# A change to a kernel

A Trainium2 kernel in raw Bass. Each change is traced through the code before it is run; then its result is given, and at the end why.

## The inputs

From the reference program:

~~~python
kernel_name = 'mk_adaln_attn_ffn_d1_seqx_r4_553b1d'
~~~

The reference program's inputs, by name, type and shape:

~~~text
x: float32 [8, 512, 256]
cond_1024: float32 [8, 256]
L0_cond_Wx: float32 [256, 256]
L0_cond_Wh: float32 [256, 256]
L0_cond_b: float32 [256]
L0_attn_A_log: float32 [64]
L0_attn_D: float32 [256]
L0_attn_C_re: float32 [256, 64]
L0_attn_C_im: float32 [256, 64]
L0_attn_log_dt: float32 [256]
L0_cond2_W_f: float32 [256, 256]
L0_cond2_b_f: float32 [256]
L0_cond2_W_i: float32 [256, 256]
L0_cond2_b_i: float32 [256]
L0_cond2_W_h: float32 [256, 256]
L0_cond2_b_h: float32 [256]
L0_ffn_router_w: float32 [256, 16]
L0_ffn_router_b: float32 [16]
L0_ffn_w_gate: float32 [16, 256, 352]
L0_ffn_w_up: float32 [16, 256, 352]
L0_ffn_w_down: float32 [16, 352, 256]
L0_ffn_sw_gate: float32 [256, 352]
L0_ffn_sw_up: float32 [256, 352]
L0_ffn_sw_down: float32 [352, 256]
~~~

## The kernel

This version passes the check below. Parts that the changes do not touch are left out, as marked.

~~~python
from contextlib import ExitStack
import concourse.bass as bass
from concourse import mybir
F32 = mybir.dt.float32
I32 = mybir.dt.int32
BF16 = mybir.dt.bfloat16
F32R = mybir.dt.float32r
ACT = mybir.ActivationFunctionType
ALU = mybir.AluOpType
AX = mybir.AxisListType
P = 128
B, S, D = 8, 512, 256
C = D // P
TB = S // P
R = B * TB
Q = 32
J = P // Q
W = D // J
G = 8
NST = 64
NH = NST // Q
NG = D // J
# ... lines 23 to 25 left out
IT = S // G // 2
# ... lines 27 to 29 left out
NE, K = 16, 2
# ... lines 31 to 33 left out
DX = D + 2
XG = 2 * CT * DX
XGP = -(-XG // 8) * 8
EW = 2 * C * F + 3 * D
N = B * S
PIECES = NE
EPS = 1e-8
WARM = 8
GR = 2 * TB
NGR = R // GR
TURNS = [[(0, t, 6, t) for t in range(4)], [(1, t, 7, t) for t in range(4)], [(c, 4, 6, c) for c in range(2)]]
EARLY = 4
AHEAD = EARLY - 1
def build(nc, x_tok, x_steps, h0_rec, h0_gate, wx_d, wh_d, b_rec_d, a_bc_d, a_q_d, dt_bc_d, dt_q_d, c_q_d, d_k_d,
          gate_w, gate_b, router_w, router_b, sh_gate, sh_up, sh_down, ex_gate, ex_up, ex_down,
          ident_d, consts_d, iota_t_d, tri_d, resets_d, iota_e_d, rows_to_d, out):
    k_pad = nc.dram_tensor("k_pad", [D, 2 * P], F32).ap()
    slots_in = nc.dram_tensor("slots_in", [NE * CAP, DX], F32).ap()
    with ExitStack() as ctx:
        def sb(name, shape, dt=F32):
            return ctx.enter_context(nc.sbuf_tensor(name, shape, dt))
# ... lines 55 to 61 stand in the diff
        a_q = sb("a_q", [P, NH])
        dt_bc = sb("dt_bc", [P, NG, J])
        dt_q = sb("dt_q", [P, NG + KG])
        c_q = sb("c_q", [P, NG, NH])
        d_k = sb("d_k", [P, IT])
        dta_q = sb("dta_q", [P, NG + KG, NH])
        lam = sb("lam", [P, NG, NH])
        gb = sb("gb", [P, 3, C])
        rw = sb("rw", [P, C, Q])
        rb = sb("rb", [P, NE])
        ident = sb("ident", [P, P])
        consts = sb("consts", [P, 8])
        iota_t = sb("iota_t", [P, P])
        tri = sb("tri", [P, 2, P])
        resets = sb("resets", [P, NE, GR + 1])
        iota_e = sb("iota_e", [P, NE])
        zero = sb("zero", [P, 512])
        sw_hi = sb("sw_hi", [P, EW], F32R)
        spare = sb("spare", [P, 512])
        rows_to = sb("rows_to", [P, R + CT])
# ... lines 82 to 89 stand in the diff
        gw = shared.enter_context(nc.sbuf_tensor("gw", [P, 3, C, D], F32))
        big = shared.enter_context(nc.sbuf_tensor("big", [P, R * D], F32))
        uT = big[:, :].rearrange("p (k t b) -> p k t b", k=C, b=B)
        hidT = big[:, :].rearrange("p (c r t) -> p c r t", c=C, t=P)
# ... lines 94 to 100 stand in the diff
        arena = shared.enter_context(nc.sbuf_tensor("arena", [P, 11776], F32))
        def part(at, shape):
            n = 1
            for s in shape:
                n *= s
            v = arena[:, at:at + n]
            if len(shape) == 2:
                return v.rearrange("p (a b) -> p a b", a=shape[0])
            if len(shape) == 3:
                return v.rearrange("p (a b c) -> p a b c", a=shape[0], b=shape[1])
            if len(shape) == 4:
                return v.rearrange("p (a b c d) -> p a b c d", a=shape[0], b=shape[1], c=shape[2])
            return v
        pw = part(4096, [2, CG * J, NST])
        qx = part(6144, [2, CG * NH, P])
        ust = part(8192, [2, CG, J, R])
        stt = part(9216, [2, CG * NH, R])
        xc = part(9728, [2, CG * NH, R])
        ysb = part(10240, [2, CG, P])
        kqx = part(10240, [KG * NH, P])
        ctmp = part(11264, [CG * NH, B])
        cblk = part(11328, [KG, NH, J])
        ksb = part(11392, [P])
        gbuf = part(0, [2 * C, 4, 512])
        scratch = [tok[:, (R - GR) * DX:]] * (NGR - 1) + [arena[:, 4096:8192]]
# ... lines 126 to 134 left out
        ssil = (part(8192, [512]), spare[:])
        gate_raw = [[in_mid(0), in_mid(512), in_mid(1024)], [in_mid(1536), in_mid(2048), in_mid(2560)],
                    [in_mid(3072), in_mid(3584), wx[:].rearrange("p c d -> p (c d)")]]
        up_raw = [[in_mid(4096), in_mid(4608), in_mid(5120)], [in_mid(5632), in_mid(6144), in_mid(6656)],
                  [in_mid(7168), in_mid(7680), wh[:].rearrange("p c d -> p (c d)")]]
# ... lines 140 to 148 left out
        def place(name, shape, dt=F32R):
            return taken.enter_context(nc.sbuf_tensor(name, shape, dt))
        OLD = 5 * C * D
        place("in_front", [P, OLD + R * D + R * DX], F32)
        ring = place("ring", [P, NSLOT * CG * J * P], F32)
        taken.close()
        taken = ExitStack()
        tiles = [ring[:, n * CG * J * P:(n + 1) * CG * J * P].rearrange("p (g j t) -> p g j t", g=CG, j=J) for n in range(NSLOT)]
        pairs = [ring[:, n * CG * J * P:(n + 2) * CG * J * P].rearrange("p (z g n) -> p z g n", z=2, g=CG) for n in range(0, NSLOT, 2)]
        sw_lo = place("sw_lo", [P, EW])
        place("weights_rest", [P, OLD - EW + R * D + R * DX + 2584], F32)
# ... lines 160 to 163 left out
        place("mid_end", [P, R * D - 6424 - 3 * 512], F32)
# ... lines 165 to 177 left out
        place("big_rest", [P, R * D - 9 * CAP - EW], F32)
# ... lines 179 to 184 left out
        place("mid_rest", [P, R * D - XGP - 2 * C * CAP], F32)
# ... lines 186 to 195 left out
        down_of = lambda w: w[:, 2 * C * F:EW].rearrange("p (f d) -> p f d", f=3)
        swg, swu, swd = gate_of(sw), up_of(sw), down_of(sw)
        ps = ctx.enter_context(nc.psum_tensor("ps", [P, 8, 512], F32))
        names = """s_first s_const s_x s_ps0 s_zero s_dtm s_dta s_lam s_kq s_kqe s_kc s_kmm s_kev s_xdone s_hist
            s_utr s_uev s_uea s_ust s_pa s_pe s_qe s_tmm s_st s_xc s_qmm s_y s_ytr s_x1 s_c s_out
            s_x1tr s_x1ev s_fmm s_cmm s_fi s_sa s_ic s_ln s_dif s_ex s_hid s_htr s_hev s_hadd s_lg s_z s_e s_cnt s_rank s_idx s_wt
            s_sw s_swhi s_swlo s_gu s_shhi s_shlo s_sahi s_salo s_smm s_ssil s_sact s_sdn s_sacc s_sc s_zf
            s_blank s_rows s_dest s_xtr s_xhi s_xev s_whg s_wlg s_whd s_wld s_emm s_esil s_eact s_ehi s_elo s_edn s_eev""".split()
        sems = {n: sem(n) for n in names}
        (s_first, s_const, s_x, s_ps0, s_zero, s_dtm, s_dta, s_lam, s_kq, s_kqe, s_kc, s_kmm, s_kev, s_xdone, s_hist,
         s_utr, s_uev, s_uea, s_ust, s_pa, s_pe, s_qe, s_tmm, s_st, s_xc, s_qmm, s_y, s_ytr, s_x1, s_c, s_out,
         s_x1tr, s_x1ev, s_fmm, s_cmm, s_fi, s_sa, s_ic, s_ln, s_dif, s_ex, s_hid, s_htr, s_hev, s_hadd, s_lg, s_z, s_e, s_cnt, s_rank, s_idx, s_wt,
         s_sw, s_swhi, s_swlo, s_gu, s_shhi, s_shlo, s_sahi, s_salo, s_smm, s_ssil, s_sact, s_sdn, s_sacc, s_sc, s_zf,
         s_blank, s_rows, s_dest, s_xtr, s_xhi, s_xev, s_whg, s_wlg, s_whd, s_wld, s_emm, s_esil, s_eact, s_ehi, s_elo, s_edn, s_eev) = [sems[n] for n in names]
        s_xs = [sem("s_xs0"), sem("s_xs1")]
# ... lines 211 to 219 stand in the diff
        s_ewg = [sem("s_ewg0"), sem("s_ewg1")]
# ... lines 221 to 231 stand in the diff
        def gate_bank(t, q):
            return (2 * t) % 6 + q if q < 2 else 2 + t
        def shared_banks(nf):
# ... lines 235 to 242 stand in the diff
                engine.wait_ge(s_utr, n + 1)
                for j in range(J):
                    last = copy(u_tok[:, Q * k:Q * k + Q, j, :].rearrange("p g (b t) -> p g b t", t=TB)[:, :, 4 * bq:4 * bq + 4, tb],
                                ps[:, 2 + n % 4, :].rearrange("p (b j g) -> p j g b", b=4, j=J)[:, j])
                last.then_inc(done, 1)
        @block.sync
        def _(sp):
            sp.dma_start(xst[:, 0], x_steps[0]).then_inc(s_xs[0], 16)
            for dst, src in first:
                sp.dma_start(dst[:], src).then_inc(s_first, 16)
            for dst, src in state:
                sp.dma_start(dst[:], src).then_inc(s_state, 16)
            sp.dma_start(xst[:, 1], x_steps[1]).then_inc(s_xs[1], 16)
            sp.wait_ge(s_zero, 1)
            sp.dma_start(k_pad[:, 0:P].rearrange("(c p) t -> p c t", p=P), zero[:, 0:C * P].rearrange("p (c t) -> p c t", c=C)).then_inc(s_kst, 16)
            sp.wait_ge(s_kst, 16)
            kv = k_pad[:, P:2 * P].rearrange("(c q j) t -> j c q t", c=J, j=KG)
            def ahead(i, z):
                sp.wait_ge(s_xdone, 2 * i + z + 1)
                sp.dma_start(xst[:, z], x_steps[bass.ds(2 * i + 2 + z, 1)].rearrange("o p k t b -> (o p) k t b")).then_inc(s_xs[z], 16)
            def kernel_home(i):
                sp.wait_ge(s_kev, i + 1)
                for j in range(KG):
                    sp.dma_start(kv[j, :, bass.ds(i, 1)].rearrange("c q t -> (c q) t"), ksb[Q * j:Q * j + J]).then_inc(s_kst, 16)
# ... lines 267 to 274 left out
            for dst, src in late:
# ... lines 276 to 278 left out
            kt = bass.AP(k_pad.tensor, 1, [[1, P], [2 * P * NG, J], [2 * P, NG], [1, P]])
# ... lines 280 to 283 left out
            for n, pair in enumerate(pairs):
                at = PIECES + 1 + CG * n
                with sp.Fori(at, at + CG) as i:
                    for z in range(2):
                        ahead(i, z)
                        sp.dma_start(pair[:, z, bass.ds(i - at, 1)].rearrange("p o (j t) -> p (o j) t", j=J),
# ... lines 290 to 339 left out
        def _(pool):
            pool.memset(zero[:], 0.0).then_inc(s_zero, 1)
            pool.memset(blank, 0.0).then_inc(s_rows, 1)
            def kernel_args(i):
                d = dta_q[:, bass.ds(KG * i, KG), :].rearrange("p g h -> p (g h)")
                pool.tensor_tensor(kqx, d.unsqueeze(2).to_broadcast([P, KG * NH, P]), iota_t[:].unsqueeze(1).to_broadcast([P, KG * NH, P]), ALU.mult).then_inc(s_kq, 1)
            def power_args(s):
                pool.tensor_tensor(pw[:, s % 2], dt_bc[:, CG * s:CG * s + CG, :].rearrange("p g j -> p (g j)").unsqueeze(2).to_broadcast([P, CG * J, NST]),
                                   a_bc[:].unsqueeze(1).to_broadcast([P, CG * J, NST]), ALU.mult).then_inc(s_pa, 1)
            pool.wait_ge(s_const, LOADED)
            pool.wait_ge(s_rows, 1)
            pool.tensor_copy(blank[:, :, D], rows_to[:, R:R + CT]).then_inc(s_blank, 1)
            pool.wait_ge(s_dta, 1)
            kernel_args(0)
            pool.wait_ge(s_dtm, 4)
            for s in range(2):
# ... lines 356 to 362 stand in the diff
                pool.tensor_tensor(uT[:, :, bass.ds(i * (-2 * G) + (S - G - G * half), G), :], group, zeros, ALU.add).then_inc(s_hist, 1)
            with pool.Fori(0, IT) as i:
                keep(i, 0)
                pool.wait_ge(s_zero, 1)
                pool.wait_ge(s_kmm, i + 1)
                kernel_args(i + 1)
                keep(i, 1)
            for s in range(2, NCH):
                pool.wait_ge(s_zero, 1)
                pool.wait_ge(s_xc, s - 1)
                power_args(s)
            pool.wait_ge(s_zf, 16 * NE)
            for g in range(NGR):
                rows = slice(GR * g, GR * (g + 1))
                pool.wait_ge(s_hev, 4 * g + 4)
                pool.wait_ge(s_wt, g + 1)
                pool.tensor_copy(hid_tok[:, rows, D], rows_to[:, rows])
                for k in range(K):
                    if k >= 1:
                        pool.wait_ge(s_sc, 16 * GR * (K * g + k))
                    pool.tensor_copy(hid_tok[:, rows, D + 1], wt[:, k, rows]).then_inc(s_rows, 1)
# ... lines 384 to 387 left out
            def rows_of(i, z):
# ... lines 389 to 392 left out
                pool.tensor_copy(share[:, z], xg[:, z, :, D + 1])
                pool.tensor_copy(dest[:, z], xg[:, z, :, D]).then_inc(s_dest, 1)
            def results_home(i, z):
# ... lines 396 to 398 left out
                for t in range(CT):
                    pool.wait_ge(s_eev, 10 * i + 5 * z + t + 1)
                    pool.wait_ge(s_zero, 1)
                    pool.indirect_dma_start(out=out[:, :], out_offset=bass.IndirectOffsetOnAxis(ap=dest[:, z, t:t + 1], axis=0),
                                            in_=yo[:, z, t], in_offset=None, bounds_check=N + CAP - 1, oob_is_err=True, compute_op=ALU.add).then_inc(s_yst[z], 16)
# ... lines 404 to 407 left out
                if e >= 1:
                    results_home((e - 1) // 2, (e - 1) % 2)
            results_home(NE // 2 - 1, 1)
        @block.tensor
        def _(pe):
            pe.wait_ge(s_zero, 1)
            zero16 = zero[:].bitcast(BF16)
            def keep_up(columns):
                nc.tensor.matmul(ps[:, 6, 0:columns], zero16[:, 0:P], zero16[:, 0:columns], start=True, stop=True)
            def kernel_sums(piece):
                half, h = piece // NH, piece % NH
                at = slice(half * P // 2, (half + 1) * P // 2)
                for j in range(KG):
                    last = nc.tensor.matmul(ps[Q * j:Q * j + J, 4, at], cblk[:, j, h], kqx[:, NH * j + h, at], start=piece == 0, stop=h == NH - 1,
                                            skip_group_check=True, tile_position=(0, Q * j))
# ... lines 423 to 462 stand in the diff
                        last = inputs_summed(1 - bank, t - 1)
                        if t == 2 * C:
                            last.then_inc(s_xdone, 1)
                    if t in (0, 5, 6, 7) and not 11 <= n < 11 + 2 * NH:
                        keep_up(256)
                    if 11 <= n < 11 + 2 * NH:
                        if n == 11:
                            pe.wait_ge(s_ps0, 1)
                            pe.wait_ge(s_kqe, i + 1)
                            pe.wait_ge(s_kc, i + 1)
                        kernel_sums(n - 11)
            pe.wait_ge(s_state, STATE_LOADED)
            with pe.Fori(0, IT) as i:
                for bank in range(2):
                    steps(i, bank)
            pe.wait_ge(s_hist, 2 * IT + 2)
            pe.wait_ge(s_kev, IT)
            pe.wait_ge(s_late, LATE)
            n = 0
            for tb in range(TB):
                for k in range(C):
                    for bq in range(2):
                        if n >= 4:
                            pe.wait_ge((s_uev, s_uea)[n % 2], (n - 4) // 2 + 1)
                        for b in range(4):
                            last = nc.tensor.transpose(ps[:, 2 + n % 4, b * P:(b + 1) * P], uT[:, k, S - (tb + 1) * P:S - tb * P, 4 * bq + b], ident[:])
                        last.then_inc(s_utr, 1)
                        n += 1
            def own_block(s, slot, use, first):
# ... lines 492 to 495 left out
                for g in range(CG):
                    if not first and g % 2 == 0:
                        pe.wait_ge(s_y, 2 * s - 3 + g // 2)
                    o = (g % 2) * (P + NST)
                    for j in range(J):
                        nc.tensor.matmul(ps[Q * j:Q * j + Q, 2 * z + g // 2, o:o + P], ust[:, z, g, j], tiles[slot][:, g, j],
                                         start=g % 2 == 0, stop=False, skip_group_check=True, tile_position=(0, Q * j))
                    for j in range(J):
                        last = nc.tensor.matmul(ps[Q * j:Q * j + Q, 2 * z + g // 2, o + P:o + P + NST], ust[:, z, g, j], pw[:, z, J * g + j],
                                                start=False, stop=False, skip_group_check=True, tile_position=(0, Q * j))
                last.then_inc(s_tmm, 1)
            def carried(s, z):
                pe.wait_ge(s_ps0, 1)
                pe.wait_ge(s_xc, s + 1)
                pe.wait_ge(s_qe, s + 1)
                for g in range(CG):
                    o = (g % 2) * (P + NST)
                    for h in range(NH):
                        for j in range(J):
                            last = nc.tensor.matmul(ps[Q * j:Q * j + Q, 2 * z + g // 2, o:o + P], xc[Q * j:Q * j + Q, z, NH * g + h], qx[Q * j:Q * j + Q, z, NH * g + h],
                                                    start=False, stop=True, skip_group_check=True, tile_position=(Q * j, Q * j))
                    if g % 2 == 1:
                        last.then_inc(s_qmm, 1)
            def by_time(s, z):
                pe.wait_ge(s_y, 2 * s + 2)
                pe.wait_ge(s_x1, s + 1)
                for g in range(CG):
                    last = nc.tensor.transpose(ps[:, 4 + z, g * P:(g + 1) * P], ysb[:, z, g], ident[:])
# ... lines 524 to 542 left out
            def x1_turned(b):
                for c in range(C):
# ... lines 545 to 548 left out
                    for tb in range(TB):
                        last = nc.tensor.transpose(ps[:, 6 + c, tb * P:(tb + 1) * P], xtok[:, 4 * b + tb, c * P:(c + 1) * P], ident[:])
                    last.then_inc(s_x1tr, 1)
            def hid_turned(b):
                pe.wait_ge(s_hid, 2 * b + 2)
                for c in range(C):
# ... lines 555 to 562 left out
                    for tb in range(TB):
                        last = nc.tensor.transpose(ps[:, 6 + c, tb * P:(tb + 1) * P], hidT[:, c, 4 * b + tb, :], ident[:])
                    last.then_inc(s_htr, 1)
            def logits(g):
# ... lines 567 to 571 left out
                for c in range(C):
                    for j in range(J):
                        last = nc.tensor.matmul(ps[Q * j:Q * j + Q, 6, 0:GR * Q].rearrange("p (r q) -> p r q", q=Q), rw[:, c],
                                                hidT[:, c, GR * g:GR * g + GR, Q * j:Q * j + Q], start=c == 0, stop=c == C - 1,
                                                skip_group_check=True, tile_position=(0, Q * j))
                last.then_inc(s_lg, 1)
            def ranks(g):
                pe.wait_ge(s_cnt, g + 1)
                pe.wait_ge(s_hev, 4 * g + 4)
                for h in range(2):
                    last = nc.tensor.matmul(ps[:, 7, h * GR * NE:(h + 1) * GR * NE], tri[:, h], rt[g][:, 9], start=True, stop=True)
                last.then_inc(s_rank, 1)
            def gate_sum(n, q):
                b, z = n // C, n % C
                for c in range(C):
                    last = nc.tensor.matmul(ps[:, gate_bank(n % NT, q), :], gw[:, q, c, z * P:(z + 1) * P], x1T[:, c, 4 * b:4 * b + 4, :].rearrange("p r t -> p (r t)"), start=c == 0, stop=c == C - 1)
# ... lines 588 to 608 left out
            def shared_gate_up(b, f):
# ... lines 610 to 629 left out
                for of, bank in zip((gate_of, up_of), shared_banks(3 * b + f)):
                    for c in range(C):
                        parts = ((sw_hi, sh_hi), (sw_hi, sh_lo), (sw_lo, sh_hi)) if b >= EARLY else ((sw, None),)
                        for p, (w, h) in enumerate(parts):
                            v = h[b % 2][:, c] if h else hidT[:, c, 4 * b:4 * b + 4, :].rearrange("p r t -> p (r t)")
                            last = nc.tensor.matmul(ps[0:fw, bank, :], of(w)[:, c, f0:f0 + fw], v, start=c == 0 and p == 0, stop=c == C - 1 and p == len(parts) - 1)
                last.then_inc(s_smm, 1)
            def inputs_turned(i, z, units):
                pe.wait_ge(s_xg[z], 16 * i + 16)
                for u in units:
                    if u == 2:
                        pe.wait_ge(s_xev, 6 * i + 3 * z + 1)
                    for c, t, bank, at in TURNS[u]:
                        last = nc.tensor.transpose(ps[:, bank, at * P:(at + 1) * P], xg[:, z, t, c * P:(c + 1) * P], ident[:])
                    last.then_inc(s_xtr, 1)
            def shared_down(b, turn=None):
# ... lines 646 to 654 left out
                for tb in range(TB):
                    if turn is not None and tb == 2:
                        inputs_turned(*turn, (2,))
                    for f, (f0, fw) in enumerate(FT):
                        for p, (a, w) in enumerate(parts):
                            last = nc.tensor.matmul(ps[:, 4 + tb // 2, (tb % 2) * D:(tb % 2 + 1) * D], a[0:fw, f, tb * P:(tb + 1) * P], down_of(w)[0:fw, f],
# ... lines 661 to 702 left out
            def gate_up(i, z, first, units=range(6)):
                pe.wait_ge(s_xev, 6 * i + 3 * z + 3)
                pe.wait_ge(s_wlg, 2 * i + z + 1)
                for m in units:
                    hf, f = m // 3, m % 3
                    f0, fw = FT[f]
                    if first and m < 2:
# ... lines 710 to 718 left out
            def down(i, z, first, turn=None):
                pe.wait_ge(s_wld, 2 * i + z + 1)
                for t in range(CT):
                    pe.wait_ge(s_elo, 12 * i + 6 * z + (3 if (t + 1) * P <= HALF else 6))
                    if not (first and t < 2):
# ... lines 724 to 726 left out
                    for f, (f0, fw) in enumerate(FT):
                        for p, (a, w) in enumerate(((eact_hi[z], ew_hi[:, z]), (eact_hi[z], ew_lo[z]), (eact_lo[z], ew_hi[:, z]))):
                            last = nc.tensor.matmul(ps[:, 4 + (z + t) % 2, 0:D], a[0:fw, f, t * P:(t + 1) * P], down_of(w)[0:fw, f], start=f == 0 and p == 0, stop=f == 2 and p == 2)
                    last.then_inc(s_edn, 1)
                    if turn is not None and t == 2:
                        inputs_turned(*turn, (2,))
            def expert(i, z, first, second, more):
                if not first:
# ... lines 735 to 737 left out
                if first:
# ... lines 739 to 758 left out
            gate_up(NE // 2 - 1, 1, False, range(4))
            down(NE // 2 - 1, 0, False)
            gate_up(NE // 2 - 1, 1, False, range(4, 6))
            down(NE // 2 - 1, 1, False)
        @block.scalar
        def _(act):
            for dst, src in loads:
                act.dma_start(dst[:], src).then_inc(s_const, 16)
            act.preload_act_table(ACT.Tanh)
            act.wait_ge(s_const, LOADED)
            nc.scalar.activation(a_bc[:], a_bc[:], ACT.Exp).then_inc(s_dtm, 1)
            nc.scalar.activation(a_q[:], a_q[:], ACT.Exp).then_inc(s_dtm, 1)
            nc.scalar.activation(dt_bc[:], dt_bc[:], ACT.Exp).then_inc(s_dtm, 1)
            nc.scalar.activation(dt_q[:], dt_q[:], ACT.Exp).then_inc(s_dtm, 1)
            act.wait_ge(s_dta, 1)
# ... lines 774 to 782 stand in the diff
                        last = nc.scalar.activation(kqx[:, n - 2], kqx[:, n - 2], ACT.Exp)
                        if n == 1 + KG * NH:
                            last.then_inc(s_kqe, 1)
            with act.Fori(0, IT) as i:
                steps(i)
            def powers(s):
                act.wait_ge(s_pa, s + 1)
                nc.scalar.activation(pw[:, s % 2], pw[:, s % 2], ACT.Exp, scale=consts[:, 4:5]).then_inc(s_pe, 1)
            def decays(s):
                for g in range(CG):
                    for h in range(NH):
                        last = nc.scalar.activation(qx[:, s % 2, NH * g + h], iota_t[:], ACT.Exp, scale=dta_q[:, CG * s + g, h:h + 1])
                last.then_inc(s_qe, 1)
            powers(0)
            u_out(act, lambda to, v: nc.scalar.activation(to, v, ACT.Copy), 1, s_uea)
# ... lines 798 to 821 left out
            def gates(n):
# ... lines 823 to 826 left out
                for q in range(2):
                    nc.scalar.activation(gbuf[:, t, q], ps[:, gate_bank(t, q), :], ACT.Sigmoid, bias=gb[:, q, z:z + 1]).then_inc(s_fi, 1)
            def logarithms(n):
                t = n % NT
                act.wait_ge(s_sa, n + 1)
                nc.scalar.activation(gbuf[:, t, 0], gbuf[:, t, 0], ACT.Ln, bias=consts[:, 6:7])
                nc.scalar.activation(gbuf[:, t, 2], gbuf[:, t, 2], ACT.Ln, bias=consts[:, 5:6]).then_inc(s_ln, 1)
            def exponentials(n):
# ... lines 835 to 838 left out
                nc.scalar.activation(gbuf[:, t, 0, 0:S - 1], gbuf[:, t, 3, 1:S], ACT.Exp, scale=-1.0, bias=total)
# ... lines 840 to 903 left out
            def inputs_hi(i, z, units):
                for u in units:
                    act.wait_ge(s_xtr, 6 * i + 3 * z + u + 1)
                    c, t, bank, at = TURNS[u][0]
                    n = len(TURNS[u])
                    if u < 2:
                        ins = nc.scalar.activation(xgT_hi[:, u, 0:n * P], ps[:, bank, 0:n * P], ACT.Copy)
                    else:
                        ins = nc.scalar.activation(xgT_hi[:, :, t * P:(t + 1) * P], ps[:, bank, at * P:(at + n) * P].rearrange("p (c t) -> p c t", c=C), ACT.Copy)
                    ins.then_inc(s_xhi, 1)
            def results_out(i, z, wait, turn=None):
                act.wait_ge(s_dest, 2 * i + z + 1)
                for t in range(CT):
# ... lines 917 to 919 left out
                    nc.scalar.activation(yo[:, z, t], ps[:, 4 + (z + t) % 2, 0:D], ACT.Copy, scale=share[:, z, t:t + 1]).then_inc(s_eev, 1)
                    if turn is not None and t == 2:
                        inputs_hi(*turn, (2,))
            def expert(i, z, first, second, third, more, last=False):
# ... lines 924 to 928 left out
                for m in range(6):
# ... lines 930 to 934 left out
                    if not (first and m < 2):
# ... lines 936 to 941 left out
                    if m == 3:
                        down_hi(i, z, not (first or second))
# ... lines 944 to 946 left out
                if first:
# ... lines 948 to 990 left out
                shared_product_hi(3 * b + 2)
            for z in range(2):
                expert(0, z, z == 0, z == 1, False, True)
            for z in range(2):
                expert(1, z, False, False, z == 0, True)
            with act.Fori(2, NE // 2 - 1) as i:
                for z in range(2):
                    expert(i, z, False, False, False, True)
            for z in range(2):
                expert(NE // 2 - 1, z, False, False, False, z == 0, z == 1)
            results_out(NE // 2 - 1, 1, True)
        @block.vector
        def _(dve):
            chain = [0]
            def link(ins):
                ins.then_inc(s_c, 1)
                chain[0] = chain[0] + 1
                dve.wait_ge(s_c, chain[0])
# ... lines 1009 to 1023 stand in the diff
            def kernel_states(i):
                c = c_q[:, bass.ds(KG * i, KG), :].rearrange("p g h -> p (g h)")
                nc.vector.tensor_tensor(cblk.rearrange("p g h j -> p (g h) j"), c.unsqueeze(2).to_broadcast([P, KG * NH, J]), consts[:, 0:J].unsqueeze(1).to_broadcast([P, KG * NH, J]), ALU.mult).then_inc(s_kc, 1)
            def kernel_out(i):
                dve.wait_ge(s_kmm, i + 1)
# ... lines 1029 to 1051 stand in the diff
            def carry(s):
                z = s % 2
                dve.wait_ge(s_tmm, s + 1)
                for hb in range(2):
                    last = nc.vector.transpose(stt[:, z].rearrange("p (hb gn) r -> p hb (gn r)", hb=2)[:, hb].rearrange("p (g n) -> p g n", g=2),
                                               ps[:, 2 * z + hb, 0:2 * (P + NST)].rearrange("p (g t) -> p g t", g=2)[:, :, P:P + NST])
                link(last)
                sv = stt[:, z].rearrange("p n (b t) -> p n b t", t=TB)
                lv = lam[:, CG * s:CG * s + CG, :].rearrange("p g h -> p (g h)").unsqueeze(2).to_broadcast([P, CG * NH, B])
                for tb in range(1, TB - 1):
                    link(nc.vector.tensor_tensor(ctmp, sv[:, :, :, tb - 1], lv, ALU.mult))
                    link(nc.vector.tensor_tensor(sv[:, :, :, tb], sv[:, :, :, tb], ctmp, ALU.add))
                cv = c_q[:, CG * s:CG * s + CG, :].rearrange("p g h -> p (g h)").unsqueeze(2).unsqueeze(3).to_broadcast([P, CG * NH, B, TB - 1])
                nc.vector.tensor_tensor(xc[:, z].rearrange("p n (b t) -> p n b t", t=TB)[:, :, :, 1:TB], sv[:, :, :, 0:TB - 1], cv, ALU.mult).then_inc(s_xc, 1)
            def add_x(s):
                dve.wait_ge(s_ytr, s + 1)
                for j in range(J):
                    xv = xtok[:, :, NG * j + CG * s:NG * j + CG * s + CG].rearrange("p r g -> p g r")
                    last = nc.vector.tensor_tensor(xv, ps[:, 4 + s % 2, :].rearrange("p (g j r) -> p j g r", g=CG, j=J)[:, j], xv, ALU.add)
# ... lines 1071 to 1084 left out
            def gate_sums(n):
                t = n % NT
                dve.wait_ge(s_fi, 2 * n + 2)
                link(nc.vector.tensor_tensor(gbuf[:, t, 2], gbuf[:, t, 0], gbuf[:, t, 1], ALU.add))
                nc.vector.scalar_tensor_tensor(gbuf[:, t, 0], gbuf[:, t, 2], EPS, gbuf[:, t, 0], ALU.mult, ALU.add).then_inc(s_sa, 1)
            def input_parts(n):
                t, z = n % NT, n % C
                dve.wait_ge(s_cmm, n + 1)
                nc.vector.scalar_tensor_tensor(gbuf[:, t, 1], ps[:, gate_bank(t, 2), :], gb[:, 2, z:z + 1], gbuf[:, t, 1], ALU.add, ALU.mult).then_inc(s_ic, 1)
            def log_sums(n):
# ... lines 1095 to 1097 left out
                link(nc.vector.tensor_tensor_scan(v(3)[:, ::-1], v(0)[:, ::-1], v(2)[:, ::-1], 0.0, ALU.add, ALU.subtract))
                nc.vector.tensor_tensor(v(2), v(3), v(2), ALU.subtract).then_inc(s_dif, 1)
            def hidden(n):
# ... lines 1101 to 1105 left out
                link(nc.vector.tensor_tensor_scan(v(2), v(2), zeros, 0.0, ALU.add, ALU.add))
                dve.wait_ge(s_ex, 2 * n + 2)
                nc.vector.scalar_tensor_tensor(hidT[:, z, 4 * b:4 * b + 4, :].rearrange("p r t -> p (r t)"), v(0), h0g[:, z, b:b + 1], v(2), ALU.mult, ALU.add).then_inc(s_hid, 1)
            def route_logits(g):
# ... lines 1110 to 1112 left out
                link(nc.vector.transpose(turned, ps[:, 6, 0:GR * Q]))
                link(nc.vector.tensor_tensor(v(0), turned.rearrange("p (r e) -> p r e", e=Q)[:, :, 0:NE], rb[:].unsqueeze(1).to_broadcast([P, GR, NE]), ALU.add))
                link(nc.vector.tensor_reduce(sm[g][:, 0], v(0), AX.X, ALU.max))
                nc.vector.tensor_tensor(v(1), v(0), sm[g][:, 0].unsqueeze(2).to_broadcast([P, GR, NE]), ALU.subtract).then_inc(s_z, 1)
            def route_choice(g):
# ... lines 1118 to 1122 left out
                nc.vector.tensor_reduce(row(1), v(2), AX.X, ALU.add)
# ... lines 1124 to 1126 left out
                link(nc.vector.scalar_tensor_tensor(v(6), v(4), -4.0, v(2), ALU.mult, ALU.add))
# ... lines 1128 to 1132 left out
                nc.vector.tensor_tensor(v(9), v(4), v(5), ALU.add).then_inc(s_cnt, 1)
            def route_slots(g):
# ... lines 1135 to 1137 left out
                rows = slice(GR * g, GR * (g + 1))
                link(nc.vector.scalar_tensor_tensor(row(11), row(1), 1e-9, row(4), ALU.mult, ALU.add))
                link(nc.vector.tensor_scalar(row(11), row(11), 1.0, None, ALU.add))
# ... lines 1141 to 1148 left out
                link(nc.vector.tensor_tensor_scan(running.rearrange("p e r -> p (e r)"), resets[:].rearrange("p e r -> p (e r)"), totals.rearrange("p e r -> p (e r)"), 0.0, ALU.mult, ALU.add))
                link(nc.vector.tensor_tensor(v(3), ps[:, 7, 0:GR * NE].rearrange("p (r e) -> p r e", e=NE), running[:, :, 1:GR + 1].rearrange("p e r -> p r e"), ALU.add))
                link(nc.vector.tensor_tensor(rt[g][:, 10:10 + K], rt[g][:, 4:4 + K], rt[g][:, 3].unsqueeze(1).to_broadcast([P, K, GR * NE]), ALU.mult))
                link(nc.vector.tensor_reduce(both(7), rt[g][:, 10:10 + K].rearrange("p k (r e) -> p k r e", e=NE), AX.X, ALU.add))
                nc.vector.tensor_scalar(both(9), both(7), float(CAP), None, ALU.is_lt)
                link(nc.vector.tensor_scalar(both(14), both(7), float(CAP - 1), float(NE * CAP), ALU.min, ALU.add))
                nc.vector.scalar_tensor_tensor(both(14), both(5), -float(CAP), both(14), ALU.mult, ALU.add)
                link(nc.vector.tensor_scalar(both(7), both(9), -float(2 * NE * CAP), float(2 * NE * CAP), ALU.mult, ALU.add))
                nc.vector.tensor_tensor(idx[:, 0:K, rows], both(7), both(14), ALU.add).then_inc(s_idx, 1)
# ... lines 1158 to 1167 left out
            def shared_sum(b):
# ... lines 1169 to 1171 left out
                for q in range(2):
                    last = nc.vector.tensor_tensor(xtok[:, 4 * b + 2 * q:4 * b + 2 * q + 2, :], ps[:, 4 + q, :].rearrange("p (r d) -> p r d", r=2), xtok[:, 4 * b + 2 * q:4 * b + 2 * q + 2, :], ALU.add)
# ... lines 1174 to 1177 left out
            def add_hidden(b):
# ... lines 1179 to 1181 left out
                rows = slice(TB * b, TB * (b + 1))
                nc.vector.tensor_tensor(xtok[:, rows], xtok[:, rows], hid_tok[:, rows, 0:D], ALU.add).then_inc(s_hadd, 1)
# ... lines 1184 to 1237 left out
            def inputs_lo(i, z, units):
                for u in units:
                    tiles = TURNS[u]
                    dve.wait_ge(s_xhi, 6 * i + 3 * z + u + 1)
                    c, t, bank, at = tiles[0]
                    n = len(tiles)
                    if u < 2:
                        ins = nc.vector.tensor_tensor(xgT_lo[:, u, 0:n * P], ps[:, bank, 0:n * P], xgT_hi[:, u, 0:n * P].bitcast(F32), ALU.subtract)
                    else:
                        ins = nc.vector.tensor_tensor(xgT_lo[:, :, t * P:(t + 1) * P], ps[:, bank, at * P:(at + n) * P].rearrange("p (c t) -> p c t", c=C),
                                                      xgT_hi[:, :, t * P:(t + 1) * P].bitcast(F32), ALU.subtract)
                    ins.then_inc(s_xev, 1)
            def expert(i, z, first, more, last=False):
                def product_lo(m):
# ... lines 1252 to 1254 left out
                    at = slice(hf * HALF, (hf + 1) * HALF)
                    nc.vector.tensor_tensor(eact_lo[z][0:fw, f, at], eprod[0:fw, m % 2], eact_hi[z][0:fw, f, at].bitcast(F32), ALU.subtract).then_inc(s_elo, 1)
                for m in range(6):
# ... lines 1258 to 1262 left out
                    if not (first and m < 2):
# ... lines 1264 to 1303 left out
def kernel(x, cond_1024, L0_cond_Wx, L0_cond_Wh, L0_cond_b, L0_attn_A_log, L0_attn_D, L0_attn_C_re, L0_attn_C_im,
# ... lines 1305 to 1307 left out
    import numpy as np
    import concourse.bacc as bacc
    from concourse.bass_utils import run_bass_kernel_spmd
    f32 = np.float32
    def rows(w):
        return np.asarray(w).reshape(C, P, -1).transpose(1, 0, 2)
    def rec(w):
        return np.asarray(w).reshape(J, C, Q, -1).transpose(0, 2, 1, 3).reshape(P, C, -1)
    def down(w):
        w = np.asarray(w)
        w = np.concatenate([w, np.zeros((3 * P - F, D), f32)])
        return w.reshape(3, P, D).transpose(1, 0, 2)
    x = np.asarray(x)
    cond = np.asarray(cond_1024)
    a_log, c_re, dt = np.asarray(L0_attn_A_log), np.asarray(L0_attn_C_re), np.asarray(L0_attn_log_dt)
    d_k = np.zeros((J, Q, IT), f32)
    d_k[:KG, :J] = np.asarray(L0_attn_D).reshape(J, IT, KG).transpose(2, 0, 1)
    steps = x.reshape(B, S // G, G, C, P).transpose(1, 4, 3, 2, 0)
    consts = np.zeros((P, 8), f32)
    consts[np.arange(P), np.arange(P) // Q] = 1
    consts[:, 4] = -(np.arange(P) + 1)
    consts[:, 5] = EPS
    consts[:, 6] = EPS * EPS
    resets = np.ones((P, NE, GR + 1), f32)
    resets[:, :, 0] = 0
    iota_e = (NE - np.arange(NE)).astype(f32)
    tri = np.stack([np.triu(np.ones((P, P)), 1) - 1, np.ones((P, P))], 1).astype(f32)
    arrays = {
        "x_tok": x.reshape(B, TB, P, D).transpose(2, 0, 1, 3).reshape(P, R, D),
        "x_steps": np.concatenate([steps, np.zeros((2, P, C, G, B), f32)]),
        "h0_rec": rec(cond.T),
# ... lines 1339 to 1345 stand in the diff
        "dt_q": np.concatenate([np.repeat(dt.reshape(J, NG), Q, 0), np.zeros((P, KG), f32)], 1),
        "c_q": c_re.reshape(J, NG, NH, Q).transpose(0, 3, 1, 2).reshape(P, NG, NH),
        "d_k": d_k.reshape(P, IT),
        "gate_w": np.stack([rows(np.asarray(w).T) for w in (L0_cond2_W_f, L0_cond2_W_i, L0_cond2_W_h)], 1),
        "gate_b": np.stack([np.asarray(v).reshape(C, P).T for v in (L0_cond2_b_f, L0_cond2_b_i, L0_cond2_b_h)], 1),
        "router_w": np.concatenate([rows(L0_ffn_router_w), np.zeros((P, C, Q - NE), f32)], 2),
        "router_b": np.broadcast_to(np.asarray(L0_ffn_router_b), (P, NE)),
        "sh_gate": rows(L0_ffn_sw_gate),
        "sh_up": rows(L0_ffn_sw_up),
        "sh_down": down(L0_ffn_sw_down),
        "ex_gate": np.stack([rows(w) for w in np.asarray(L0_ffn_w_gate)]),
        "ex_up": np.stack([rows(w) for w in np.asarray(L0_ffn_w_up)]),
        "ex_down": np.stack([down(w) for w in np.asarray(L0_ffn_w_down)]),
        "ident": np.eye(P, dtype=f32),
        "consts": consts,
        "iota_t": np.broadcast_to(-np.arange(P, dtype=f32), (P, P)),
        "tri": tri,
        "resets": resets,
        "iota_e": np.broadcast_to(iota_e, (P, NE)),
        "rows_to": np.concatenate([np.arange(N, dtype=f32).reshape(P, R), N + np.arange(CAP, dtype=f32).reshape(P, CT)], 1),
    }
    arrays = {"in_" + n: np.ascontiguousarray(a) for n, a in arrays.items()}
    nc = bacc.Bacc("TRN2", target_bir_lowering=False, num_devices=1)
    args = [nc.dram_tensor(n, a.shape, mybir.dt.from_np(a.dtype), kind="ExternalInput").ap() for n, a in arrays.items()]
    out = nc.dram_tensor("out", [N + CAP, D], F32, kind="ExternalOutput").ap()
    build(nc, *args, out)
    got = run_bass_kernel_spmd(nc, [arrays], core_ids=[0]).results[0]["out"]
    return got[0:N].reshape(P, B, TB, D).transpose(1, 2, 0, 3).reshape(B, S, D)
~~~

## The check

Each version is built for the chip and then run in the instruction-level simulator with its race detector on. The run must end, and the outputs must be finite and agree with the reference within bounds. A version can fail by a data race, a semaphore race, a deadlock, NaN or inf, wrong values, a read of memory that it has not written, or a refusal by the build. The simulator fills memory that was never written with NaN and refuses most reads of bytes that still belong to an earlier tile.

## Change 1, to the kernel above

~~~diff
--- before.py
+++ after.py
@@ -55,7 +55,7 @@
         def sem(name):
             return ctx.enter_context(nc.semaphore(name))
         xtok = sb("xtok", [P, R, D])
-        brow = sb("brow", [G * B, D])
+        bias = sb("bias", [P, C])
         h0r = sb("h0r", [P, C, B])
         h0g = sb("h0g", [P, C, B])
         a_bc = sb("a_bc", [P, NST])
@@ -82,8 +82,6 @@
         share = sb("share", [P, 2, CT])
         dest = sb("dest", [P, 2, CT], I32)
         xst = sb("xst", [P, 2, C, G, B])
-        xw = spare[:].rearrange("p (n d) -> p n d", n=2)
-        zt = sb("zt", [P, 2, W])
         shared = ExitStack()
         wx = shared.enter_context(nc.sbuf_tensor("wx", [P, C, D], F32))
         wh = shared.enter_context(nc.sbuf_tensor("wh", [P, C, D], F32))
@@ -94,7 +92,7 @@
         tok = shared.enter_context(nc.sbuf_tensor("tok", [P, R * DX], F32))
         u_tok = tok[:, 0:R * D].rearrange("p (g j r) -> p g j r", j=J, r=R)
         hid_tok = tok[:, :].rearrange("p (r d) -> p r d", d=DX)
-        hring = tok[:, 7168:7168 + 2 * G * C * Q].rearrange("p (n k q) -> p n k q", n=2 * G, k=C)
+        hring = tok[:, 7168:7168 + 2 * G * C * B].rearrange("p (n k b) -> p n k b", n=2 * G, k=C)
         mid = shared.enter_context(nc.sbuf_tensor("mid", [P, R * D], F32))
         x1T = mid[:, :].rearrange("p (c r t) -> p c r t", c=C, t=P)
         blank = mid[:, 0:CT * DX].rearrange("p (t d) -> p t d", t=CT)
@@ -211,9 +209,7 @@
         s_kst = sem("s_kst")
         s_state = sem("s_state")
         s_late = sem("s_late")
-        s_xin = sem("s_xin")
         s_sum = [sem("s_sum0"), sem("s_sum1")]
-        s_zt = [sem("s_zt0"), sem("s_zt1")]
         s_h = [sem("s_h0"), sem("s_h1")]
         s_tile = [sem("s_tile%d" % n) for n in range(NSLOT)]
         s_yst = [sem("s_yst0"), sem("s_yst1")]
@@ -221,11 +217,11 @@
         s_ewd = [sem("s_ewd0"), sem("s_ewd1")]
         s_xg = [sem("s_xg0"), sem("s_xg1")]
         block = ctx.enter_context(nc.Block())
-        first = ((wx, wx_d), (ident, ident_d), (brow, b_rec_d))
+        first = ((wx, wx_d), (bias, b_rec_d))
         state = ((wh, wh_d), (h0r, h0_rec))
         loads = ((a_q, a_q_d), (dt_q, dt_q_d), (a_bc, a_bc_d),
                  (dt_bc, dt_bc_d), (c_q, c_q_d), (d_k, d_k_d), (consts, consts_d), (iota_t, iota_t_d), (rows_to, rows_to_d))
-        late = ((tri, tri_d), (h0g, h0_gate), (gw, gate_w), (gb, gate_b), (rw, router_w), (rb, router_b),
+        late = ((ident, ident_d), (tri, tri_d), (h0g, h0_gate), (gw, gate_w), (gb, gate_b), (rw, router_w), (rb, router_b),
                 (resets, resets_d), (iota_e, iota_e_d))
         FIRST_LOADED, STATE_LOADED, LOADED, LATE = 16 * len(first), 16 * len(state), 16 * len(loads), 16 * len(late)
         NT = 2 * C
@@ -235,8 +231,10 @@
             if nf < 3 * AHEAD:
                 return ((0, 1), (4, 5), (4, 5))[nf % 3]
             return nf % 2, 2 + nf % 2
-        def sums_at(t, half):
-            return ps[:, 2 * half + t % 2, 0:Q]
+        def sums_at(bank, t, o):
+            return ps[:, 2 * bank + o, B * t:B * t + B]
+        def columns(j, o):
+            return slice(W * j + Q * o, W * j + Q * o + Q)
         def u_out(engine, copy, half, done):
             for n in range(half, 2 * C * TB, 2):
                 tb, k, bq = n // (2 * C), n // 2 % C, n % 2
@@ -356,7 +354,7 @@
                 power_args(s)
             zeros = zero[:, 0:C * G * B].rearrange("p (k t b) -> p k t b", k=C, b=B)
             def keep(i, half):
-                group = hring[:, G * half:G * half + G, :, 0:B][:, ::-1].rearrange("p t k b -> p k t b")
+                group = hring[:, G * half:G * half + G][:, ::-1].rearrange("p t k b -> p k t b")
                 pool.wait_ge(s_zero, 1)
                 pool.wait_ge(s_h[0], 2 * G * i + G * half + G + 1)
                 pool.wait_ge(s_h[1], 2 * G * i + G * half + G + 1)
@@ -423,40 +421,30 @@
                 if piece == 2 * NH - 1:
                     last.then_inc(s_kmm, 1)
             def inputs_summed(bank, n):
-                c, cols = n % C, slice(n // C * P, n // C * P + P)
-                return nc.tensor.matmul(ps[0:G * B, 5, cols], xst[:, bank, c].rearrange("p t b -> p (t b)"), wx[:, c, cols], start=c == 0, stop=c == C - 1,
-                                        skip_group_check=True)
-            def seed(bank, t):
-                for half in range(2):
-                    for j in range(J):
-                        nc.tensor.matmul(sums_at(t, half)[Q * j:Q * j + B], ident[:, B * t:B * t + B], xw[:, bank, j * W + half * Q:j * W + half * Q + Q],
-                                         start=True, stop=False, skip_group_check=True, tile_position=(0, Q * j))
+                o, c = n // C, n % C
+                for j in range(J):
+                    last = nc.tensor.matmul(ps[Q * j:Q * j + Q, 2 * bank + o, 0:G * B], wx[:, c, columns(j, o)], xst[:, bank, c].rearrange("p t b -> p (t b)"),
+                                            start=c == 0, stop=c == C - 1, skip_group_check=True, tile_position=(0, Q * j))
+                return last
             for _ in range(WARM):
                 keep_up(512)
+            pe.wait_ge(s_ps0, 1)
             pe.wait_ge(s_first, FIRST_LOADED)
             pe.wait_ge(s_xs[0], 16)
             for n in range(2 * C):
                 last = inputs_summed(0, n)
             last.then_inc(s_xdone, 1)
-            pe.wait_ge(s_ps0, 1)
-            pe.wait_ge(s_xin, 1)
-            seed(0, 0)
             def steps(i, bank):
                 for t in range(G):
                     n = bank * G + t
                     for k in range(C):
                         pe.wait_ge(s_h[k], 2 * G * i + n + 1)
-                        for half in range(2):
+                        for o in range(C):
                             for j in range(J):
-                                last = nc.tensor.matmul(sums_at(t, half)[Q * j:Q * j + B], hring[:, (n - 1) % (2 * G), k, 0:B], wh[:, k, j * W + half * Q:j * W + half * Q + Q],
+                                last = nc.tensor.matmul(sums_at(bank, t, o)[Q * j:Q * j + Q], wh[:, k, columns(j, o)], hring[:, (n - 1) % (2 * G), k],
                                                         start=False, stop=k == C - 1, skip_group_check=True, tile_position=(0, Q * j))
                             if k == C - 1:
-                                last.then_inc(s_sum[half], 1)
-                    if t < G - 1:
-                        seed(bank, t + 1)
-                    else:
-                        pe.wait_ge(s_xin, 2 * i + bank + 2)
-                        seed(1 - bank, 0)
+                                last.then_inc(s_sum[o], 1)
                     if t == 1:
                         pe.wait_ge(s_xs[1 - bank], 16 * i + 16 + 16 * bank)
                     if 1 <= t <= 2 * C:
@@ -774,9 +762,11 @@
             nc.scalar.activation(lam[:], dta_q[:, 0:NG], ACT.Exp, scale=-float(P)).then_inc(s_lam, 1)
             def steps(i):
                 for n in range(2 * G):
-                    for half in range(2):
-                        act.wait_ge(s_sum[half], 2 * G * i + n + 1)
-                        nc.scalar.activation(zt[:, n % 2, half * Q:half * Q + Q], sums_at(n, half), ACT.Tanh).then_inc(s_zt[half], 1)
+                    if n % G == 0:
+                        act.wait_ge(s_hist, 2 * i + n // G + 1)
+                    for o in range(C):
+                        act.wait_ge(s_sum[o], 2 * G * i + n + 1)
+                        nc.scalar.activation(hring[:, n, o], sums_at(n // G, n % G, o), ACT.Tanh, bias=bias[:, o:o + 1]).then_inc(s_h[o], 1)
                     if 2 <= n < 2 + KG * NH:
                         if n == 2:
                             act.wait_ge(s_kq, i + 1)
@@ -1009,15 +999,9 @@
             nc.vector.memset(ps[:, 0:5], 0.0).then_inc(s_ps0, 1)
             nc.vector.memset(xc[:], 0.0).then_inc(s_hist, 2)
             nc.vector.memset(ctmp, 0.0).then_inc(s_x1, 2)
-            nc.vector.memset(xw[G * B:P], 0.0)
-            def inputs_out(done, bank):
-                dve.wait_ge(s_xdone, done)
-                nc.vector.tensor_tensor(xw[0:G * B, bank], ps[0:G * B, 5, 0:D], brow[:], ALU.add).then_inc(s_xin, 1)
-            dve.wait_ge(s_first, FIRST_LOADED)
-            inputs_out(1, 0)
             dve.wait_ge(s_state, STATE_LOADED)
             for k in range(C):
-                nc.vector.tensor_copy(hring[:, 2 * G - 1, k, 0:B], h0r[:, k]).then_inc(s_h[k], 1)
+                nc.vector.tensor_copy(hring[:, 2 * G - 1, k], h0r[:, k]).then_inc(s_h[k], 1)
             dve.wait_ge(s_const, LOADED)
             dve.wait_ge(s_dtm, 4)
             nc.vector.tensor_tensor(dta_q[:], dt_q[:].unsqueeze(2).to_broadcast([P, NG + KG, NH]), a_q[:].unsqueeze(1).to_broadcast([P, NG + KG, NH]), ALU.mult).then_inc(s_dta, 1)
@@ -1029,23 +1013,9 @@
                 dve.wait_ge(s_kst, 16 * KG * i + 16)
                 nc.vector.tensor_scalar(ksb[:, 1:P], ps[:, 4, 1:P], 1.0, None, ALU.mult)
                 nc.vector.tensor_tensor(ksb[:, 0:1], ps[:, 4, 0:1], d_k[:, bass.ds(i, 1)], ALU.add).then_inc(s_kev, 1)
-            def turn(i, n):
-                if n % G == 0:
-                    dve.wait_ge(s_hist, 2 * i + n // G + 1)
-                for k in range(C):
-                    dve.wait_ge(s_zt[k], 2 * G * i + n + 1)
-                    nc.vector.transpose(hring[:, n, k], zt[:, n % 2, k * Q:(k + 1) * Q]).then_inc(s_h[k], 1)
-            def steps(i):
-                for n in range(2 * G):
-                    turn(i, n)
-                    if n % G == 6:
-                        inputs_out(2 * i + n // G + 2, 1 - n // G)
-                    if n == 4:
-                        kernel_states(i)
-                    if n == 15:
-                        kernel_out(i)
             with dve.Fori(0, IT) as i:
-                steps(i)
+                kernel_states(i)
+                kernel_out(i)
             u_out(dve, lambda to, v: nc.vector.tensor_copy(to, v), 0, s_uev)
             def states(s):
                 nc.vector.tensor_scalar(ust[:, s % 2].rearrange("p g j r -> p (g j r)"), u_tok[:, CG * s:CG * s + CG].rearrange("p g j r -> p (g j r)"), 1.0, None, ALU.mult).then_inc(s_ust, 1)
@@ -1339,7 +1309,7 @@
         "h0_gate": rows(cond.T),
         "wx": rows(L0_cond_Wx),
         "wh": rec(L0_cond_Wh),
-        "b_rec": np.broadcast_to(np.asarray(L0_cond_b), (G * B, D)),
+        "b_rec": np.asarray(L0_cond_b).reshape(J, C, Q).transpose(0, 2, 1).reshape(P, C),
         "a_bc": np.broadcast_to(a_log, (P, NST)),
         "a_q": np.tile(a_log.reshape(NH, Q).T, (J, 1)),
         "dt_bc": np.broadcast_to(dt.reshape(J, NG).T, (P, NG, J)),
~~~

### Trace

1. The hunks in order.
- `brow` is replaced by `bias` [P, C].
- `xw` (a view of `spare`) and `zt` are removed.
- `hring` shrinks to 16 slots × C × B, at the same base 7168 in `tok`.
- Semaphores `s_xin` and `s_zt` go.
- `first` now holds wx and bias. `ident` moves to `late`.
- `sums_at(bank, t, o)` becomes `ps[:, 2 * bank + o, B * t:B * t + B]`, and `columns(j, o)` is new.
- `keep` drops its `0:B` slice.
- PE: `inputs_summed` writes banks 2·bank+o, columns 0:64. `seed` goes. The recurrent matmul takes wh as stationary and `hring` as moving.
- ACT: tanh writes `hring` directly with a bias and increments `s_h`. It takes over the `s_hist` wait.
- DVE: `inputs_out` and `turn` go. The loop keeps `kernel_states` and `kernel_out`.
- Host: `b_rec` is re-laid out.

2. Layout. Does the tanh output index match the rows of wh? `columns(j, o)` starts at 64j+32o and lands on partitions 32j..32j+31, so partition 32j+q with o holds feature 64j+32o+q. `rec` reshapes (J, C, Q) and puts feature (2j+c)·32+q at partition 32j+q, chunk c. These are equal. `b_rec` uses the same reshape and transpose. The values agree.

3. Accumulation. `inputs_summed(bank, n)` with c==0 has start=True on [32 partitions, 64 columns] of bank 2·bank+o. As the Trainium skill's PSUM page states, this clears that bank's bits on the quadrant and then sets them on the written columns. c==1 adds. Recurrent matmuls with start=False then add on columns 8t..8t+7, all inside 0:64. No second start hits that bank before its eight steps end, because the next group goes to the other pair of banks. This closes.

4. First reads. `bias` is read by ACT, which has no `s_first` wait of its own. Its tanh waits `s_sum[o]`, whose producer is PE, and PE passed `pe.wait_ge(s_first, FIRST_LOADED)` with 32 = 16·2. `ident` is next used in the transposes after `pe.wait_ge(s_late, LATE)`, and LATE is computed from the longer tuple. `hring` slot 15 is written by DVE from h0r before `s_h` reaches 1. All ordered.

5. Reuse of `hring`. ACT at n=0 of trip i waits `s_hist` ≥ 2i+1; at n=8, 2i+2. `s_hist` starts at 2 from the memset, then gains one per `keep`. For i=1, n=0: value 3 means keep(0,0) is done. For n=8: value 4 means keep(0,1) is done. For i=0 both pass at once, with slots 0 to 14 not yet holding anything needed. Slot 15 holds h0 until n=15, and PE read it at n=0, before `s_sum` 1. This closes for middle and last trips by the same count.

6. `s_h` counts. DVE gives 1; ACT at step n of trip i brings it to 16i+n+2. PE at step n waits 16i+n+1, which is the tanh of step n−1. There is no cycle: PE → `s_sum` → ACT → `s_h` → PE. Pool waits 16i+8·half+9, which is tanh of step 8·half+7. Right.

7. Input sums against earlier reads. At t=1 in a group, PE has passed `s_h[0]` and `s_h[1]` for tanh of that group's t=0, so every tanh of the prior group is complete before `inputs_summed(1 - bank, 0)` writes the other pair of banks. Ordered. The first sums in banks 0 and 1 come after the new `pe.wait_ge(s_ps0, 1)`, behind the DVE memset. Ordered.

8. DVE loop. `kernel_states(i)` overwrites `cblk`. It follows `kernel_out(i-1)`, which waited `s_kmm` ≥ i, so PE has finished reading `cblk`. PE's next write to bank 4 waits `s_kc` i+1, raised behind `kernel_out(i)`'s reads on the same queue. `s_xdone` is still consumed by SP's `ahead`. No wait lost its producer.

9. Does a recurrent write share a bank with a tanh still reading? Take trip 0, bank 0, n=1, t=1. PE runs k=0 first: `pe.wait_ge(s_h[k], 2 * G * i + n + 1)`, i.e. `s_h[0]` ≥ 2. That is met when ACT finishes o=0 of step 0. PE then loops `for o in range(C)`, and for o=1 writes `ps[.., 1, 8:16]` in all four quadrants.

Meanwhile ACT, right after o=0, issues o=1 of step 0, which reads `ps[:, 1, 0:8]` in all four quadrants. PE's wait on `s_h[1]` ≥ 2, which would cover that read, comes only at k=1, after the k=0 o=1 writes. ACT's `s_sum[1]` wait was met by the previous step. So the read and the write have no order between them.

10. Are the differing columns an excuse? The PSUM page states that a TensorE write and a ScalarE read in one bank × quadrant collide even at disjoint columns, and that guarding must go by bank and quadrant. The columns differ (0:8 and 8:16); bank 1 and the quadrants are the same.

The removed form was `ps[:, 2 * half + t % 2, 0:Q]`, which put successive steps in different banks. The new form keeps t=0..7 of a group in one bank, so this recurs at each t≥1: middle trip n=11 uses bank 3, columns 16:24 read and 24:32 written; last n=15 uses bank 3, 48:56 and 56:64. Only t=0 changes bank.

11. Is overlap realistic in time? After o=0 completes, PE needs only four small matmuls for o=0 before its o=1 writes, while ACT's next small activation runs at about 0.2 µs or more. The windows coincide. For o=0 there is no conflict, since `s_h[0]` covers that read.

12. Weighing. Layout, accumulation bits, first reads, slot reuse and counts close. The one fault is the unordered PE write and ACT read of bank 2·bank+1, present from the second recurrent step. The columns are disjoint, so values would be right if it went unseen. The forecast is a data race by PSUM bank conflict at step n=1.

Verdict before the run: it fails with a data race (chance of passing: 10 in 100).

### Result

The version failed with a data race.

~~~text
PsumBankConflict: PSUM bank conflict (core 0): PE WRITE(ps) and the earlier Activation READ(ps) both use PSUM bank 1, partitions 0-31, and nothing orders them: the earlier instruction is Activation instruction #16 and engine PE is only synchronized with Activation instructions through #15.
Prior Instruction I-4588 : ACT Activation wait:S[s_sum1]>=R[Activation_tmp_4583] out=[dt.float32@tok_set+7176:[[8256, 128], [1, 8]]] in=[dt.float32@ps_set+512:[[4096, 128], [1, 8]], dt.float32@bias_set+1:[[2, 128], [1, 1]], 1, 0] func=ActivationFunctionType.Tanh  update:S[s_h1]++1
Current Instruction I-1467 :  PE Matmult out=[dt.float32@ps_set+520:[[4096, 32], [1, 8]]] in=[dt.float32@tok_set+7168:[[8256, 128], [1, 8]], dt.float32@wh_set+32:[[512, 128], [1, 32]]] start_tensor_calc=False stop_tensor_calc=False tile_size=(128, 32) tile_position=(0, 0) 
~~~

## Trying a fix

Step 9 found it. Activation #16 reads `ps_set+512` and writes `tok_set+7176`, slot 0, o=1; PE's `ps_set+520` write uses `tok_set+7168` and `wh_set+32`, so k=0, o=1. That write needs `s_h[1]`, while `s_h[0]` still suffices for o=0.

~~~diff
--- before.py
+++ after.py
@@ -439,6 +439,6 @@
                     n = bank * G + t
                     for k in range(C):
-                        pe.wait_ge(s_h[k], 2 * G * i + n + 1)
                         for o in range(C):
+                            pe.wait_ge(s_h[max(k, o)], 2 * G * i + n + 1)
                             for j in range(J):
                                 last = nc.tensor.matmul(sums_at(bank, t, o)[Q * j:Q * j + Q], wh[:, k, columns(j, o)], hring[:, (n - 1) % (2 * G), k],
~~~

The k=0, o=1 writes now follow the previous step's tanh from that bank; o=0 remains behind `s_h[0]`. At k=1 both tanhs are already covered. The awaited `s_h[1]` depends only on the previous step's `s_sum[1]`, so no cycle appears, and no increment count changes. The remaining risk is a second fault hidden behind this early stop, such as a wait lost with the removed DVE steps. The counts of `s_hist`, `s_kc` and `s_kmm` still close, so a pass is likely. Chance of passing: 86 in 100.

The patched version passed the check.

The run confirms the cure: no bank conflict remains and the second fault that the forecast allowed for did not show. The patched version was not run on a chip. It gives up one overlap, that of the k = 0, o = 1 matmuls with the previous step's o = 1 tanh; the k = 0, o = 0 matmuls keep theirs. Waiting for both `s_h` before the k loop would also do, with less overlap.

The try's "depends only on the previous step's `s_sum[1]`" is too narrow. ACT issues the o = 1 tanh behind its o = 0 tanh, so that step's `s_sum[0]` stands before it too, and at the start of a group so does `s_hist`; the first `s_h[1]` comes from DVE. None of these needs a matmul of the waiting step, so there is still no cycle.

## Why change 1 failed

The rule is the Trainium skill's, on its PSUM page: a TensorE write and a ScalarE read in one bank × quadrant collide even at disjoint columns. Before the change, `2 * half + t % 2` put successive steps in different banks. A chip would be harmed whenever the two overlap: PSUM_COLLISION, and mostly wrong data for the reader (not run).

The trace in hindsight. The forecast for the change was right, by the reported cause. Steps 9 and 10 decided it and hold; the banks and columns for n = 11 and n = 15 recount correctly.

Two statements are false. Step 8: "waits `s_kc` i+1, raised behind `kernel_out(i)`'s reads"; the increment behind those reads comes from `kernel_states(i+1)` and makes `s_kc` i+2. The order still holds. Step 12: "values would be right if it went unseen"; by the rule above, a colliding read mostly gets wrong data, disjoint columns included.

Step 11's overlap in time is an estimate, not run. The result settles that the pair is unordered. The patched version passed with a changed wait alone, so the rest of the change needed no repair for this check.

To carry over. When accumulators of successive steps are packed into one PSUM bank, check that each matmul write is ordered against every ScalarE or VectorE access to that bank × quadrant, read or write, not only to its own columns, in the actual nesting of the loops.
